# A change to a kernel

A Trainium2 kernel in raw Bass. Each change is traced through the code before it is run; then its result is given, and at the end why.

## The inputs

From the reference program:

~~~python
kernel_name = 'mk_xattn_seq_d2_seqx_r2_f3b50f'
~~~

The reference program's inputs, by name, type and shape:

~~~text
x: float32 [16, 512, 512]
ctx_1024: float32 [16, 77, 512]
mask_Bx1xSxS2_fk0: float32 [16, 1, 512, 77]
mask_1xS2_bf0: bool [1, 77]
L0_xattn_Wq: float32 [512, 512]
L0_xattn_bq: float32 [512]
L0_xattn_Wk: float32 [512, 512]
L0_xattn_bk: float32 [512]
L0_xattn_Wv: float32 [512, 512]
L0_xattn_bv: float32 [512]
L0_xattn_Wo: float32 [512, 512]
L0_xattn_bo: float32 [512]
L0_xattn_gamma: float32 [512]
L0_xattn_beta: float32 [512]
L1_xattn_m_norm_w: float32 [512]
L1_xattn_in_proj_w: float32 [512, 2320]
L1_xattn_conv_w: float32 [1280, 4]
L1_xattn_conv_b: float32 [1280]
L1_xattn_dt_bias: float32 [16]
L1_xattn_A_log: float32 [16]
L1_xattn_D_skip: float32 [16]
L1_xattn_gnorm_w: float32 [1024]
L1_xattn_out_proj_w: float32 [1024, 512]
L1_xattn_ca_ln_w: float32 [512]
L1_xattn_ca_ln_b: float32 [512]
L1_xattn_Wq: float32 [512, 512]
L1_xattn_Wk: float32 [512, 512]
L1_xattn_Wv: float32 [512, 512]
L1_xattn_Wo: float32 [512, 512]
~~~

## The kernel

This version passes the check below. Parts that the changes do not touch are left out, as marked.

~~~python
import math
from contextlib import ExitStack
import concourse.bass as bass
from concourse import mybir
F32 = mybir.dt.float32
F32R = mybir.dt.float32r
U8 = mybir.dt.uint8
ALU = mybir.AluOpType
ACT = mybir.ActivationFunctionType
AX_X = mybir.AxisListType.X
P = 128
D = 512
KT = D // P
S = 512
TQ = S // P
# ... lines 16 to 19 left out
DI = 1024
MI = DI // P
HM = 16
NS = 128
# ... lines 24 to 31 left out
    def __init__(self, sem, per=1, step=1):
        self.sem = sem
# ... lines 34 to 36 left out
class Signals:
    def __init__(self, nc, prefix):
        self.nc, self.prefix, self.sems = nc, prefix, []
    def one(self, name, per=1, step=1):
        self.sems.append(self.nc.alloc_semaphore(f"{self.prefix}_{name}"))
        return Signal(self.sems[-1], per, step)
    def dma(self, name, per=1):
        return self.one(name, per, 16)
# ... lines 45 to 51 left out
    def wait_ge(self, signal, row=0, k=None):
        count = signal.count(row, k)
        if count > self.met.get(signal.sem, 0):
            self.met[signal.sem] = count
            self.engine.wait_ge(signal.sem, count)
# ... lines 57 to 74 left out
def keys_values(nc, a, scratch):
    with ExitStack() as ctx:
        def sb(name, shape, dt=F32):
            return ctx.enter_context(nc.sbuf_tensor(f"kv_{name}", shape, dt))
        rows = a["ctxT"].shape[1] // KV_TILE
# ... lines 80 to 90 left out
        x_loaded = s.dma("x_loaded")
        wv_loaded = [[s.dma(f"wv{l}{k}_loaded") for k in range(KT)] for l in range(2)]
        wk_loaded = [s.dma(f"wk{l}_loaded") for l in range(2)]
        bk_loaded, bv_loaded = s.dma("bk_loaded"), s.dma("bv_loaded")
# ... lines 95 to 99 left out
        k0_stored, k1_stored = s.dma("k0_stored"), s.dma("k1_stored")
        v_stored = [s.dma(f"v{l}_stored") for l in range(2)]
        block = ctx.enter_context(nc.Block())
        def columns(b):
            return slice(b * KV_TILE, (b + 1) * KV_TILE)
# ... lines 105 to 126 left out
        def scalar_program(e):
            w = Waiter(e)
            for l in range(2):
                for k in range(KT):
                    w.wait_ge(wv_loaded[l][k])
                    e.activation(wv[l][0][:, k, :], wv_raw[l][:, k, :], ACT.Copy).then_inc(wv_high.sem, 1)
            def split(b):
                w.wait_ge(x_loaded, b)
                w.wait_ge(v_summed[1], b - 1)
                e.activation(x_s[0][:], x_in[:], ACT.Copy).then_inc(x_high.sem, 1)
            for t in range(rows + 1):
# ... lines 138 to 144 left out
                e.activation(v_s[1][:], ps[0:KV_TILE, 1, :], ACT.Copy).then_inc(v_ready[1].sem, 1)
                w.wait_ge(k_summed[1], b)
                w.wait_ge(k1_stored, b - 1)
                e.activation(k1s[:], ps[:, 3, 0:KT * KV_TILE].rearrange("p (m t) -> p m t", m=KT), ACT.Copy).then_inc(k1_ready.sem, 1)
        @block.vector
        def vector_program(e):
            w = Waiter(e)
            for l in range(2):
                for k in range(KT):
                    w.wait_ge(wv_loaded[l][k])
                    w.wait_ge(wv_high, 0, l * KT + k)
                    e.scalar_tensor_tensor(out=wv[l][1][:, k, :], in0=wv_raw[l][:, k, :], scalar=1.0, in1=wv[l][0][:, k, :].bitcast(F32),
                                           op0=ALU.mult, op1=ALU.subtract).then_inc(wv_low.sem, 1)
            for t in range(rows + 1):
                if t < rows:
                    w.wait_ge(x_high, t)
                    e.tensor_tensor(x_s[1][:], x_in[:], x_s[0][:].bitcast(F32), ALU.subtract).then_inc(x_low.sem, 1)
# ... lines 162 to 204 left out
def layer0(nc, a, scratch, shared, rows):
# ... lines 206 to 209 left out
    with ExitStack() as ctx:
        def sb(name, shape, dt=F32):
            return ctx.enter_context(nc.sbuf_tensor(f"l0_{name}", shape, dt))
        x_in = sb("x_in", [P, KT, S])
        xs = [sb(f"x{h}", [P, 2, KT, S], F32R) for h in "hl"]
        wq, wo = ([sb(f"{n}{h}", [P, KT, D], F32R) for h in "hl"] for n in ("wq", "wo"))
        bq, bo, gamma, beta = sb("bq", [P, KT]), sb("bo", [P, D]), sb("gamma", [P, D]), sb("beta", [P, D])
        ones = sb("ones", [C, HD0])
        win = shared[:, 0:KT * (2 * CONVD + HM - 2 * NS)].rearrange("p (k n) -> p k n", k=KT)
        norm = shared[:, win.shape[1] * win.shape[2]:win.shape[1] * win.shape[2] + KT]
        qt = sb("qt", [P, QR, S])
        kt = sb("kt", [P, 2, KT, C])
        v = sb("v", [C, 2, D])
        m_in, mf = sb("m_in", [C, S]), sb("mf", [C, 2, S])
        pt = sb("pt", [C, PR, HPT, S])
        rd, nr, cn = sb("rd", [P, S]), sb("nr", [P, S]), sb("cn", [P, S])
        cs = [sb(f"c{h}", [P, 2, KT, S], F32R) for h in "hl"]
# ... lines 227 to 229 left out
        sq = sb("sq", [P, D])
# ... lines 231 to 235 left out
        raw = {"wq": res, "wo": y}
# ... lines 237 to 239 left out
        wq_loaded, wo_loaded = ([s.dma(f"{n}{k}_loaded") for k in range(KT)] for n in ("wq", "wo"))
        wq_high, wo_high, wq_low, wo_low = (s.one(n) for n in ("wq_high", "wo_high", "wq_low", "wo_low"))
        bq_loaded, bo_loaded, gamma_loaded, beta_loaded = (s.dma(n) for n in ("bq_loaded", "bo_loaded", "gamma_loaded", "beta_loaded"))
        bq_scaled, ones_set = s.one("bq_scaled"), s.one("ones_set")
        xT_loaded = [s.dma(f"xT{k}_loaded") for k in range(KT)]
        x_high, x_low = s.one("x_high"), s.one("x_low")
        keys_loaded, values_loaded = ([s.dma(f"{n}{i}_loaded") for i in range(2)] for n in ("keys", "values"))
        mask_loaded, factor = s.dma("mask_loaded"), s.one("factor")
# ... lines 248 to 250 left out
        x_loaded, y_stored = ([s.dma(f"{n}{i}") for i in range(r)] for n, r in (("x_loaded", XR), ("y_stored", YR)))
# ... lines 252 to 254 left out
        rms_ready, rinv_log, rinv_guess, rinv_step, rinv_stored = s.one("rms_ready"), s.one("rinv_log"), s.one("rinv_guess"), s.one("rinv_step", 4), s.dma("rinv_stored")
        win_loaded, norm_loaded = s.dma("win_loaded"), s.dma("norm_loaded")
# ... lines 257 to 260 left out
        def tensor_program(e):
            w = Waiter(e)
            def score(i):
# ... lines 264 to 267 left out
                for j in range(HPT):
                    part = slice(j * HD0, (j + 1) * HD0)
                    done = e.matmul(ps[0:C, j, :], kt[part, b % 2, m, :], qt[part, i % QR, :], start=True, stop=True)
                done.then_inc(scored.sem, 1)
            def query(i):
                b, m = divmod(i, KT)
                for k in range(KT):
# ... lines 275 to 277 left out
                    done = mm3(e, ps[:, QUERY, :], [w_[:, k, m * P:(m + 1) * P] for w_ in wq], [x_[:, b % 2, k, :] for x_ in xs], k == 0, k == KT - 1)
# ... lines 279 to 291 left out
            def project(i):
                b, q = divmod(i, TQ)
                w.wait_ge(summed, i - 1)
                for k in range(KT):
                    w.wait_ge(wo_low, k)
                    w.wait_ge(c_low, b * KT + k)
                    done = mm3(e, ps[:, OUT, :], [c_[:, b % 2, k, q * P:(q + 1) * P] for c_ in cs], [w_[:, k, :] for w_ in wo], k == 0, k == KT - 1)
# ... lines 299 to 309 left out
        def scalar_program(e):
# ... lines 311 to 315 left out
            def split_x(i):
# ... lines 317 to 319 left out
                e.activation(xs[0][:, b % 2, k, :], x_in[:, k, :], ACT.Copy).then_inc(x_high.sem, 1)
            def guess(i):
# ... lines 322 to 325 left out
                e.activation(rd[:], rd[:], ACT.Exp, scale=-1.0).then_inc(guessed.sem, 1)
            def normalise(i):
                b, q = divmod(i, TQ)
                w.wait_ge(shift_ready, b)
                w.wait_ge(wo_low, KT - 1)
                w.wait_ge(y_stored[i % YR], i // YR - 1)
                w.wait_ge(squared, i - YR)
                e.activation(y[:, i % YR, :], res[:, i % RR, :], ACT.Identity, bias=shift[:, q:q + 1], scale=rstd[:, q:q + 1]).then_inc(normed.sem, 1)
            def square(i):
# ... lines 335 to 338 left out
                e.activation(sq[:], y[:, i % YR, :], ACT.Square, scale=D ** -0.5, accum_out=ms[:, q:q + 1]).then_inc(squared.sem, 1)
            def root(b, v_, y_, ready, log, guess_):
# ... lines 341 to 343 left out
                e.activation(y_[:], y_[:], ACT.Exp, scale=-0.5).then_inc(guess_.sem, 1)
            for k in range(KT):
                split_x(k)
                w.wait_ge(wq_loaded[k])
                e.activation(wq[0][:, k, :], raw["wq"][:, k, :], ACT.Copy, scale=HD0 ** -0.5).then_inc(wq_high.sem, 1)
            for t in range(END):
# ... lines 350 to 355 left out
                if t < KT:
                    w.wait_ge(wo_loaded[t])
                    e.activation(wo[0][:, t, :], raw["wo"][:, t, :], ACT.Copy, scale=1.0).then_inc(wo_high.sem, 1)
# ... lines 359 to 373 left out
                if 0 <= t - DIVIDE < SLOTS:
# ... lines 375 to 377 left out
                    e.activation(cs[0][:, b % 2, m, :], cn[:], ACT.Copy).then_inc(c_high.sem, 1)
                if 0 <= t - MASK < SLOTS:
                    i = t - MASK
                    w.wait_ge(clipped, i)
                    e.activation(pt[:, i % PR, :, :], pt[:, i % PR, :, :], ACT.Exp).then_inc(exped.sem, 1)
        @block.vector
        def vector_program(e):
            w = Waiter(e)
            def split_weight(name, k, whole, loaded, high, low, scale):
                w.wait_ge(loaded[k])
                w.wait_ge(high, k)
                e.scalar_tensor_tensor(out=whole[1][:, k, :], in0=raw[name][:, k, :], scalar=scale, in1=whole[0][:, k, :].bitcast(F32),
                                       op0=ALU.mult, op1=ALU.subtract).then_inc(low.sem, 1)
# ... lines 391 to 407 left out
            def divide(i):
# ... lines 409 to 412 left out
                e.scalar_tensor_tensor(out=nr[:], in0=nr[:], scalar=2.0, in1=rd[:], op0=ALU.subtract, op1=ALU.mult).then_inc(inverse.sem, 1)
# ... lines 414 to 421 left out
            for t in range(END):
                if t < KT:
                    split_weight("wo", t, wo, wo_loaded, wo_high, wo_low, 1.0)
                if 0 <= t - MASK < SLOTS:
# ... lines 426 to 429 left out
                    e.tensor_tensor(pt[:, i % PR, :, :], ps[0:C, 0:HPT, :], mf[:, i // KT % 2, :].unsqueeze(1).broadcast_to([C, HPT, S]), ALU.mult).then_inc(masked.sem, 1)
# ... lines 431 to 441 left out
        def gpsimd_program(e):
# ... lines 443 to 453 left out
            def split_x(i):
                b, k = divmod(i, KT)
                w.wait_ge(x_high, i)
                e.tensor_tensor(xs[1][:, b % 2, k, :], x_in[:, k, :], xs[0][:, b % 2, k, :].bitcast(F32), ALU.subtract).then_inc(x_low.sem, 1)
            for k in range(KT):
                split_x(k)
            for t in range(END):
# ... lines 461 to 470 left out
                if 0 <= t - DIVIDE - 1 < SLOTS:
# ... lines 472 to 474 left out
                    e.tensor_tensor(cs[1][:, b % 2, m, :], cn[:], cs[0][:, b % 2, m, :].bitcast(F32), ALU.subtract).then_inc(c_low.sem, 1)
# ... lines 476 to 501 left out
        def sync_program(e):
# ... lines 503 to 515 left out
            for k in range(KT):
                load_xT(k)
                e.dma_start(raw["wq"][:, k, :], wide(a["Wq0"])[:, k, :]).then_inc(wq_loaded[k].sem, 16)
            e.dma_start(bq[:], tiles(a["bq0"]), allow_slow_non_contiguous=True).then_inc(bq_loaded.sem, 16)
            load_keys(0)
            for k in range(KT):
                e.dma_start(raw["wo"][:, k, :], wide(a["Wo0"])[:, k, :]).then_inc(wo_loaded[k].sem, 16)
# ... lines 523 to 556 left out
def mamba(nc, a, scratch, shared, rows):
    ZC, XC, BC, CC, DC = 0, DI, 2 * DI, 2 * DI + NS, 2 * DI + 2 * NS
    NCONV = CONVD // P
    PER = MI + 1
    X, ZX, ST, Y, ACC = 0, 1, 2, 3, 4
    LATE = S - P
    GR = 3
    with ExitStack() as ctx:
        def sb(name, shape, dt=F32):
            return ctx.enter_context(nc.sbuf_tensor(f"mb_{name}", shape, dt))
        sb("shared", [P, SHARED])
        wi = [sb(f"wi{h}", [P, KT, DC + HM], F32R) for h in "hl"]
        wo, gw = [sb(f"wo{h}", [P, MI, D], F32R) for h in "hl"], sb("gw", [P, MI])
        cw, cb, skip = sb("cw", [P, NCONV, TAPS]), sb("cb", [P, NCONV]), sb("skip", [P, MI])
        dtb, am = sb("dtb", [HM, 1]), sb("am", [HM, 1])
        eyes = sb("eyes", [P, TQ, P])
        eye = eyes[:, 0, :]
        ones = sb("ones", [P, 1])
        d1 = sb("d1", [HM, S])
        ps = ctx.enter_context(nc.psum_tensor("mb_ps", [P, 8, 512], F32))
        s = Signals(nc, "mb")
        ctx.callback(s.clear)
        places = iter(range(0, SHARED, S))
        def part(*shape):
            n = math.prod(shape)
            start = [next(places) for _ in range(n // S)][0]
            flat = shared[:, start:start + n]
            names = " ".join("abc"[:len(shape)])
# ... lines 585 to 593 stand in the diff
        gm, cp = part(GR, 2, S), part(2, 2, LATE)
        xp, xw, hs = sb("xp", [P, 2, TQ, P]), sb("xw", [P, TQ - 1, P]), sb("hs", [P, TQ - 1, P])
        u, sq, ssq = part(2, S), sb("sq", [P, S]), sb("ssq", [P, 2, S])
        us = [sb(f"us{h}", [P, 2, S], F32R) for h in "hl"]
        bk, ct, g = sb("bk", [P, TQ, P]), sb("ct", [P, S]), sb("g", [P, S])
        v, ex, ul = sb("v", [HM, S]), sb("ex", [HM, S]), sb("ul", [HM, S])
        dtT, dg, dl = sb("dtT", [P, TQ, HM]), sb("dg", [HM, TQ, HM]), sb("dl", [P, TQ, HM])
        so = sb("so", [P, TQ])
        starts, ends = slice(0, S, P), slice(P - 1, S, P)
        SMALL = LATE
        wo_loaded, wo_high, wo_low = [s.dma(f"wo{q}_loaded") for q in range(TQ)], s.one("wo_high"), s.one("wo_low")
        ri_loaded, y_loaded = s.dma("ri_loaded"), [s.dma(f"y{q}_loaded") for q in range(TQ)]
        y_scaled, y_turned, yt_high, yt_low = (s.one(n) for n in ("y_scaled", "y_turned", "yt_high", "yt_low"))
        dt_summed, dt_biased, dt_negated, dt_exp, dt_grown = (s.one(n) for n in ("dt_summed", "dt_biased", "dt_negated", "dt_exp", "dt_grown"))
        dt_lost, dt_log, dt_fixed, dt_ready, decay = (s.one(n) for n in ("dt_lost", "dt_log", "dt_fixed", "dt_ready", "decay"))
        cb_summed, cb_tap, cb_conv, cb_ready = s.one("cb_summed", 2), s.one("cb_tap", 2), s.one("cb_conv", 6), s.one("cb_ready", 2)
        starts_kept, starts_cleared, prefix, ends_spread = (s.one(n) for n in ("starts_kept", "starts_cleared", "prefix", "ends_spread"))
        decay_stored, prefix_stored = s.dma("decay_stored"), s.dma("prefix_stored")
        decay_loaded, prefix_loaded = ([s.dma(f"{n}{i}_loaded") for i in range(r)] for n, r in (("decay", GR), ("prefix", 2)))
# ... lines 613 to 618 left out
        ssq_added, o_step, o_ready, o_stored = s.one("ssq_added"), s.one("o_step"), s.one("o_ready"), [s.dma(f"o{q}_stored") for q in range(TQ)]
        so_summed, so_ready, so_stored = s.one("so_summed"), s.one("so_ready"), s.dma("so_stored")
# ... lines 621 to 627 left out
        def batch_at(t, slot, behind=0):
            b, m = divmod(t, PER)
            return [b - behind] if m == slot and 0 <= b - behind < rows else []
        with ExitStack() as c2:
            block = c2.enter_context(nc.Block())
            @block.tensor
            def tensor_program(e):
                w = Waiter(e)
# ... lines 636 to 642 stand in the diff
                    i = b * MI + m
                    w.wait_ge(bk_ready, b)
                    w.wait_ge(xw_ready, i)
                    w.wait_ge(h_step, i - 1)
                    w.wait_ge(dtT_ready, b)
                    w.wait_ge(dl_ready, b)
                    if m == MI - 1 and b + 1 < rows:
# ... lines 650 to 653 left out
                def turn_x(b, m):
# ... lines 655 to 657 left out
                    for c in range(TQ):
                        done = e.transpose(ps[:, ZX, c * P:(c + 1) * P], xs[:, i % 3, c * P:(c + 1) * P], eye)
                    done.then_inc(x_turned.sem, 1)
                def project_x(b, m):
# ... lines 662 to 664 left out
                    else:
                        w.wait_ge(cb_conv, b, 2)
                    project(b, X, XC + m * P, P, x_summed)
                def project_z(b, m):
# ... lines 669 to 671 left out
                    else:
                        w.wait_ge(cb_conv, b)
                    project(b, ZX, ZC + m * P, P, z_summed)
                def outputs(b, m):
# ... lines 676 to 682 left out
                    for c in range(TQ):
                        for j in range(2):
                            rows_j = slice(j * 64, (j + 1) * 64)
                            done = e.matmul(ps[rows_j, Y, c * P:(c + 1) * P], xp[:, i % 2, c, rows_j], gm[:, i % GR, j, c * P:(c + 1) * P], start=True, stop=(c == 0))
                        for j in range(2 if c else 0):
                            rows_j = slice(j * 64, (j + 1) * 64)
                            done = e.matmul(ps[rows_j, Y, c * P:(c + 1) * P], hs[:, c - 1, rows_j], cp[:, i % 2, j, (c - 1) * P:c * P], start=False, stop=True)
                    done.then_inc(y_summed.sem, 1)
                def project_out(b, m, q):
                    i = b * MI + m
                    w.wait_ge(wo_low, m)
                    w.wait_ge(u_low, i)
                    if m == 0:
                        w.wait_ge(o_ready, (b - 1) * TQ + q)
                        w.wait_ge(so_ready, b - 1)
                    done = mm3(e, ps[:, ACC + q, :], [u_[:, i % 2, q * P:(q + 1) * P] for u_ in us], [w_[:, m, :] for w_ in wo], m == 0, m == MI - 1)
# ... lines 699 to 705 stand in the diff
                    elif q:
                        w.wait_ge(xp_ready, b * MI - 1)
                    else:
                        w.wait_ge(x_conv, b * MI - 1)
                    for k in range(KT):
                        done = e.transpose(ps[:, q % 2, k * P:(k + 1) * P], y[:, q, k * P:(k + 1) * P], eye)
                    done.then_inc(y_turned.sem, 1)
# ... lines 713 to 718 left out
                def turn_b(b):
                    w.wait_ge(g_ready, b)
                    for c in range(TQ):
                        done = e.transpose(ps[:, Y, c * P:(c + 1) * P], bk[:, c, :], eye)
                    done.then_inc(b_turned.sem, 1)
                def turn_small(b):
# ... lines 725 to 727 left out
                    e.matmul(ps[:, ST, SMALL + TQ * HM:SMALL + 2 * TQ * HM], ones[0:HM, :].broadcast_to([HM, P]), dg[:], start=True, stop=True)
                    for c in range(TQ):
                        done = e.transpose(ps[:, ST, SMALL + c * HM:SMALL + (c + 1) * HM], v[:, c * P:(c + 1) * P], eye[0:HM, 0:HM])
                    done.then_inc(small_turned.sem, 1)
                def total_squares(b):
                    w.wait_ge(ssq_added, b * MI + MI - 1)
                    w.wait_ge(o_ready, b * TQ)
                    for c in range(TQ):
                        done = e.matmul(ps[:, ACC, c:c + 1], ssq[:, b % 2, c * P:(c + 1) * P], ones[:], start=True, stop=True)
                    done.then_inc(so_summed.sem, 1)
                for t in SLOTS:
# ... lines 739 to 744 left out
                    for b in batch_at(t, 1):
                        gram(b)
                    for q in range(TQ):
                        for b in made_ready(t):
                            turn_y(b, q)
                        if q == 2:
                            for b in batch_at(t, 1):
# ... lines 752 to 758 left out
                    for b in batch_at(t, 0):
                        turn_small(b)
                    for b in batch_at(t, 3, 1):
                        total_squares(b)
                    for b in made_ready(t):
# ... lines 764 to 766 left out
                        project(b, ST, DC, HM, dt_summed)
                        project(b, ZX, BC, P, cb_summed)
            @block.scalar
            def scalar_program(e):
                w = Waiter(e)
                def scale_y(b, q):
                    w.wait_ge(ri_loaded, b)
                    w.wait_ge(y_loaded[q], b)
                    e.activation(y[:, q, :], y[:, q, :], ACT.Copy, scale=ri[:, q:q + 1]).then_inc(y_scaled.sem, 1)
                def split_y(b, q):
                    w.wait_ge(y_turned, b * TQ + q)
                    w.wait_ge(z_summed, b * MI - 1)
                    e.activation(yt[0][:, :, q * P:(q + 1) * P], ps[:, q % 2, :].rearrange("p (k t) -> p k t", k=KT), ACT.Copy).then_inc(yt_high.sem, 1)
                def tap_cb(b, n):
                    j = ((CC, BC)[n] - XC) // P
                    w.wait_ge(cb_summed, b, n)
                    w.wait_ge(x_ready, b * MI - 2 + n)
                    e.activation(cv[:, n, :], ps[:, (X, ZX)[n], :], ACT.Identity, bias=cb[:, j:j + 1], scale=cw[:, j, TAPS - 1:TAPS]).then_inc(cb_tap.sem, 1)
                def finish_cb(b, n):
                    w.wait_ge(cb_conv, b, 3 * n + 2)
                    if n:
                        w.wait_ge(st_summed, b * MI - 1)
                    else:
                        w.wait_ge(cp_ready, b * MI - 1)
                    e.activation((ct[:], bk[:].rearrange("p c n -> p (c n)"))[n], cv[:, n, :], ACT.Silu).then_inc(cb_ready.sem, 1)
                def split_u(b, m):
# ... lines 793 to 795 left out
                    e.activation(us[0][:, i % 2, :], u[:, i % 2, :], ACT.Copy).then_inc(u_high.sem, 1)
# ... lines 797 to 800 left out
                    e.activation(sq[:] if m else ssq[:, b % 2, :], u[:, i % 2, :], ACT.Square).then_inc(u_squared.sem, 1)
                def tap_x(b, m):
# ... lines 803 to 808 left out
                    e.activation(cv[:, m % 2, :], ps[:, X, :], ACT.Identity, bias=cb[:, m:m + 1], scale=cw[:, m, TAPS - 1:TAPS]).then_inc(x_tap.sem, 1)
                def finish_x(b, m):
# ... lines 811 to 814 left out
                    e.activation(xs[:, i % 3, :], cv[:, m % 2, :], ACT.Silu).then_inc(x_ready.sem, 1)
                def finish_z(b, m):
                    i = b * MI + m
                    w.wait_ge(z_summed, i)
                    w.wait_ge(u_ready, i - 3)
                    e.activation(sz[:, i % 3, :], ps[:, ZX, :], ACT.Silu).then_inc(z_ready.sem, 1)
                e.dma_start(gw[:], tiles(a["gnorm1"]), allow_slow_non_contiguous=True).then_inc(small_loaded.sem, 16)
                e.dma_start(cb[:], tiles(a["cb"]), allow_slow_non_contiguous=True).then_inc(small_loaded.sem, 16)
# ... lines 823 to 845 stand in the diff
                        w.wait_ge(xp_ready, b * MI - 1)
                        e.activation(dtT[:], ps[:, ST, SMALL:SMALL + TQ * HM].rearrange("p (c h) -> p c h", c=TQ), ACT.Copy).then_inc(dtT_ready.sem, 1)
                        w.wait_ge(h_step, b * MI - 1)
                        e.activation(dl[:], ps[:, ST, SMALL + TQ * HM:SMALL + 2 * TQ * HM].rearrange("p (c h) -> p c h", c=TQ), ACT.Copy).then_inc(dl_ready.sem, 1)
                    for b in batch_at(t, 4, 1):
                        w.wait_ge(so_summed, b)
                        w.wait_ge(so_stored, b - 1)
                        e.activation(so[:], ps[:, ACC, 0:TQ], ACT.Copy).then_inc(so_ready.sem, 1)
# ... lines 854 to 857 left out
                    for b in batch_at(t, 1):
                        w.wait_ge(g_summed, b)
                        w.wait_ge(gm_ready, b * MI - 1)
                        e.activation(g[:], ps[:, Y, :], ACT.Copy).then_inc(g_ready.sem, 1)
                        w.wait_ge(b_turned, b)
                        e.activation(bk[:], ps[:, Y, :].rearrange("p (c n) -> p c n", c=TQ), ACT.Copy).then_inc(bk_ready.sem, 1)
                    for b in batch_at(t, 3, 1):
                        for q in range(TQ):
                            w.wait_ge(o_step, b * MI + MI - 1)
                            if b + 1 < rows:
                                w.wait_ge(y_turned, (b + 1) * TQ + q)
                            e.activation(y[:, q, :], ps[:, ACC + q, :], ACT.Copy).then_inc(o_ready.sem, 1)
# ... lines 870 to 881 stand in the diff
                        e.activation(ex[:], ex[:], ACT.Exp).then_inc(dt_exp.sem, 1)
                        w.wait_ge(dt_lost, b)
                        e.activation(ul[:], ul[:], ACT.Ln).then_inc(dt_log.sem, 1)
                        tap_cb(b, 1)
            @block.vector
            def vector_program(e):
                w = Waiter(e)
                def convolve(row, first, bank, j, ring, tap, tap_row, tap_k, conv):
                    for n in range(1, TAPS):
                        k = TAPS - 1 - n
                        if n == 1:
                            w.wait_ge(tap, tap_row, tap_k)
                        else:
                            w.wait_ge(conv, row, first + n - 2)
                        e.scalar_tensor_tensor(out=cv[:, ring, n:S], in0=ps[:, bank, 0:S - n], scalar=cw[:, j, k:k + 1],
                                               in1=cv[:, ring, n:S], op0=ALU.mult, op1=ALU.add).then_inc(conv.sem, 1)
                def join(b, m):
# ... lines 899 to 903 left out
                    e.scalar_tensor_tensor(out=u[:, i % 2, :], in0=xs[:, i % 3, :], scalar=skip[:, m:m + 1], in1=ps[:, Y, :], op0=ALU.mult, op1=ALU.add).then_inc(w_ready.sem, 1)
                def carry(b, m):
# ... lines 906 to 909 left out
                    for c in range(1, TQ - 1):
                        w.wait_ge(h_step, i, c - 1)
                        w.wait_ge(dl_ready, b)
                        for j in range(2):
                            cols = slice(j * 64, (j + 1) * 64)
# ... lines 915 to 917 left out
                def weigh_x(b, m):
# ... lines 919 to 923 left out
                    e.tensor_tensor(xp[:, i % 2, :, :].rearrange("p c (j d) -> p c j d", j=2),
                                    ps[:, ZX, :].rearrange("p (c j d) -> p c j d", c=TQ, j=2),
                                    dtT[:, :, 2 * m:2 * m + 2].unsqueeze(3).broadcast_to([P, TQ, 2, 64]), ALU.mult).then_inc(xp_ready.sem, 1)
                def scan(b, m, j):
                    i = b * MI + m
                    w.wait_ge(decay_loaded[i % GR], i // GR)
                    e.tensor_tensor_scan(gm[:, i % GR, j, :], gm[:, i % GR, j, :], eyes[:].rearrange("p c t -> p (c t)"), 0.0, ALU.mult, ALU.add).then_inc(l_ready.sem, 1)
                def split_u(b, m):
                    i = b * MI + m
                    w.wait_ge(u_high, i)
                    w.wait_ge(o_step, i - 2)
                    e.tensor_tensor(us[1][:, i % 2, :], u[:, i % 2, :], us[0][:, i % 2, :].bitcast(F32), ALU.subtract).then_inc(u_low.sem, 1)
                def split_y(b, q):
                    cols = slice(q * P, (q + 1) * P)
                    w.wait_ge(yt_high, b * TQ + q)
                    e.tensor_tensor(yt[1][:, :, cols], ps[:, q % 2, :].rearrange("p (k t) -> p k t", k=KT),
# ... lines 940 to 969 stand in the diff
                        e.memset(ex[:, starts], 0.0).then_inc(starts_cleared.sem, 1)
                        w.wait_ge(starts_cleared, b)
                        w.wait_ge(prefix_stored, b - 1)
                        e.tensor_tensor_scan(ul[:], ex[:], d1[:], 0.0, ALU.mult, ALU.add).then_inc(prefix.sem, 1)
                        w.wait_ge(prefix, b)
                        w.wait_ge(small_turned, b - 1)
                        e.tensor_tensor(dg[:], eye[0:HM, 0:HM].unsqueeze(1).broadcast_to([HM, TQ, HM]),
                                        ul[:, ends].unsqueeze(2).broadcast_to([HM, TQ, HM]), ALU.mult).then_inc(ends_spread.sem, 1)
# ... lines 978 to 982 left out
                            scan(b, m, j)
                    if t < 0:
                        split_y(0, 0)
                        split_y(0, 1)
                    for b, m in tile_of(t):
                        i = b * MI + m
                        convolve(i, 0, X, m, m % 2, x_tap, i, None, x_conv)
# ... lines 990 to 995 stand in the diff
                        e.tensor_scalar(v[:], ps[0:HM, ST, :], dtb[:, 0:1], None, ALU.add).then_inc(dt_biased.sem, 1)
                        w.wait_ge(dt_biased, b)
                        w.wait_ge(decay_stored, b - 1)
                        w.wait_ge(starts_kept, b - 1)
                        e.scalar_tensor_tensor(out=ex[:], in0=v[:], scalar=-1.0, in1=v[:], op0=ALU.mult, op1=ALU.min).then_inc(dt_negated.sem, 1)
                        w.wait_ge(dt_exp, b)
                        w.wait_ge(prefix_stored, b - 1)
                        w.wait_ge(ends_spread, b - 1)
# ... lines 1004 to 1011 stand in the diff
                def gate(b, m):
                    i = b * MI + m
                    w.wait_ge(w_ready, i)
                    w.wait_ge(z_ready, i)
                    e.tensor_tensor(u[:, i % 2, :], u[:, i % 2, :], sz[:, i % 3, :], ALU.mult).then_inc(u_ready.sem, 1)
                def weigh_state(b, m, j):
                    i = b * MI + m
                    cols = slice(j * 64, (j + 1) * 64)
# ... lines 1020 to 1029 left out
                def weigh_c(b, m, j):
# ... lines 1031 to 1033 left out
                    e.tensor_tensor(cp[:, i % 2, j, :], ct[:, P:S], cp[:, i % 2, j, :], ALU.mult).then_inc(cp_ready.sem, 1)
                for t in SLOTS:
# ... lines 1036 to 1041 left out
                    for b, m in tile_of(t - 3):
                        i = b * MI + m
                        w.wait_ge(u_squared, i)
                        if m:
                            e.tensor_tensor(ssq[:, b % 2, :], ssq[:, b % 2, :], sq[:], ALU.add).then_inc(ssq_added.sem, 1)
# ... lines 1047 to 1049 left out
            def sync_program(e):
                w = Waiter(e)
                def load_y(b):
                    w.wait_ge(y_scaled, b * TQ - 1)
                    w.wait_ge(wo_low, MI - 1 if b else -1)
                    e.dma_start(ri[:], scratch["rinv"][b]).then_inc(ri_loaded.sem, 16)
                    for q in range(TQ):
                        w.wait_ge(y_turned, (b - 1) * TQ + q)
                        w.wait_ge(o_stored[q], b - 2)
                        e.dma_start(y[:, q, :], scratch["y"][b, :, q, :]).then_inc(y_loaded[q].sem, 16)
                def spread_rows(b, m):
                    i = b * MI + m
                    w.wait_ge(decay_stored, b)
                    w.wait_ge(y_summed, i - GR)
                    e.dma_start(gm[:, i % GR, :, :], scratch["decay"][b, 2 * m:2 * m + 2, :].unsqueeze(0).broadcast_to([P, 2, S])).then_inc(decay_loaded[i % GR].sem, 16)
                    w.wait_ge(prefix_stored, b)
                    w.wait_ge(y_summed, i - 2)
                    e.dma_start(cp[:, i % 2, :, :], scratch["prefix"][b, 2 * m:2 * m + 2, P:S].unsqueeze(0).broadcast_to([P, 2, LATE])).then_inc(prefix_loaded[i % 2].sem, 16)
                def load_wo(m):
# ... lines 1069 to 1077 stand in the diff
                for m in range(TQ):
                    load_wo(m)
                for t in SLOTS:
                    for b in batch_at(t, 0):
                        w.wait_ge(starts_cleared, b)
                        e.dma_start(scratch["decay"][b], ex[:]).then_inc(decay_stored.sem, 16)
                        w.wait_ge(prefix, b)
                        e.dma_start(scratch["prefix"][b], ul[:]).then_inc(prefix_stored.sem, 16)
                    for b, m in tile_of(t):
                        spread_rows(b, m)
                        if m == TQ and b + 1 < rows:
                            load_y(b + 1)
                    for m in range(2 * t + TQ, min(2 * t + TQ + 2, MI)) if t >= 0 else ():
                        load_wo(m)
                    for b in batch_at(t, 3, 1):
# ... lines 1093 to 1095 left out
                    for b in batch_at(t, 4, 1):
                        w.wait_ge(so_ready, b)
                        e.dma_start(scratch["ssq"][b], so[:]).then_inc(so_stored.sem, 16)
# ... lines 1099 to 1101 left out
def layer1(nc, a, scratch, out, rows):
# ... lines 1103 to 1106 left out
    with ExitStack() as ctx:
        def sb(name, shape, dt=F32):
            return ctx.enter_context(nc.sbuf_tensor(f"l1_{name}", shape, dt))
        wq, wo = ([sb(f"{n}{h}", [P, KT, D], F32R) for h in "hl"] for n in ("wq", "wo"))
        qb = sb("qb", [P, KT])
        eye = sb("eye", [P, P])
# ... lines 1113 to 1116 left out
        xt = [sb(f"x{n}", [P, 2, KT, S], F32R) for n in "hl"]
        qt = sb("qt", [P, 2, KT, S])
# ... lines 1119 to 1122 left out
        pt = sb("pt", [C, 2, 2, KT, S])
        cs = [sb(f"c{n}", [P, 2, KT, S], F32R) for n in "hl"]
# ... lines 1125 to 1131 left out
        raw = {"wq": qt[:, 0, :, :], "wo": qt[:, 1, :, :]}
        XN, QU, SC, PT, VA, OU = 0, 1, 2, 4, 6, 7
        s = Signals(nc, "l1")
        lw_loaded, lb_loaded, kmask_loaded, eye_loaded = (s.dma(n) for n in ("lw_loaded", "lb_loaded", "kmask_loaded", "eye_loaded"))
        wq_loaded, wo_loaded = ([s.dma(f"{n}{k}_loaded") for k in range(KT)] for n in ("wq", "wo"))
        wq_high, wo_high, wq_low, wo_low = (s.one(n) for n in ("wq_high", "wo_high", "wq_low", "wo_low"))
        qb_summed, qb_ready, lw_scaled = s.one("qb_summed"), s.one("qb_ready"), s.one("lw_scaled")
        mask_float, keep_ready, neg_ready = (s.one(n) for n in ("mask_float", "keep_ready", "neg_ready"))
        ss_loaded, keys_loaded = s.dma("ss_loaded"), s.dma("keys_loaded")
        o_loaded, y_loaded = ([s.dma(f"{n}{i}_loaded") for i in range(IR)] for n in "oy")
        h_stored = [s.dma(f"h{i}_stored") for i in range(HR)]
        rest_loaded, stored = ([s.dma(f"{n}{i}") for i in range(LR)] for n in ("rest_loaded", "stored"))
        values_loaded = [s.dma(f"values{i}_loaded") for i in range(2)]
# ... lines 1145 to 1155 left out
        def tensor_program(e):
# ... lines 1157 to 1160 left out
            for m in range(KT):
                for k in range(KT):
                    done = e.matmul(ps[:, QU, m:m + 1], raw["wq"][:, k, m * P:(m + 1) * P], lb[:, k:k + 1], start=(k == 0), stop=(k == KT - 1))
            done.then_inc(qb_summed.sem, 1)
            def score(i):
# ... lines 1166 to 1169 left out
                for m in range(KT):
                    for j in range(2):
                        part = slice(j * HD1, (j + 1) * HD1)
                        done = e.matmul(ps[:, SC + j, m * C:(m + 1) * C], qt[part, b % 2, m, q * P:(q + 1) * P], km[part, b % 2, m, :], start=True, stop=True)
                done.then_inc(scored.sem, 1)
            def spread_weights(i):
                w.wait_ge(weighted, i)
                w.wait_ge(p_ready, 2 * i - 1)
                for j in range(2):
                    for m in range(KT):
                        done = e.transpose(ps[0:C, PT + j, m * P:(m + 1) * P], sc[:, i % SR, j, m, :], eye[:])
                    done.then_inc(p_turned.sem, 1)
            def turn(i):
# ... lines 1183 to 1185 left out
                for k in range(KT):
                    done = e.transpose(ps[:, XN, k * P:(k + 1) * P], xn[:, i % NR, k * P:(k + 1) * P], eye[:])
# ... lines 1188 to 1206 left out
            def project(i):
                b, q = divmod(i, TQ)
                w.wait_ge(c_low, last(b))
                w.wait_ge(wo_low, KT - 1)
                w.wait_ge(out_ready, i - 1)
                for k in range(KT):
                    done = mm3(e, ps[:, OU, :], [c_[:, b % 2, k, q * P:(q + 1) * P] for c_ in cs], [w_[:, k, :] for w_ in wo], k == 0, k == KT - 1)
# ... lines 1214 to 1228 left out
        def scalar_program(e):
# ... lines 1230 to 1234 left out
            def root(b, v_, y_, ready, log, guess):
# ... lines 1236 to 1238 left out
                e.activation(y_[:], y_[:], ACT.Exp, scale=-0.5).then_inc(guess.sem, 1)
# ... lines 1240 to 1247 left out
            for t in range(END):
                if 0 <= t - TURN < SLOTS:
# ... lines 1250 to 1253 left out
                    e.activation(xt[0][:, b % 2, :, q * P:(q + 1) * P], ps[:, XN, :].rearrange("p (k t) -> p k t", k=KT), ACT.Copy).then_inc(xt_high.sem, 1)
                if 0 <= t - SPREAD < SLOTS:
                    i = t - SPREAD
                    b, q = divmod(i, TQ)
                    for j in range(2):
                        w.wait_ge(p_turned, 2 * i + j)
                        w.wait_ge(valued, last(b - 2))
                        e.activation(pt[:, b % 2, j, :, q * P:(q + 1) * P], ps[0:C, PT + j, :].rearrange("c (m t) -> c m t", m=KT), ACT.Copy).then_inc(p_ready.sem, 1)
                if 0 <= t - SCORE < SLOTS:
# ... lines 1263 to 1265 left out
                    for j in range(2):
                        for m in range(KT):
                            done = e.activation(sc[:, i % SR, j, m, :], sc[:, i % SR, j, m, :], ACT.Exp, bias=mx[:, i % SR, j, m:m + 1],
# ... lines 1269 to 1272 left out
                if 0 <= t - NORM < SLOTS:
# ... lines 1274 to 1277 left out
                    e.activation(xn[:, i % NR, :], h[:, i % HR, :], ACT.Identity, bias=shift[:, q:q + 1], scale=rstd[:, q:q + 1]).then_inc(normed.sem, 1)
                if t < SLOTS and t % TQ == TQ - 1:
                    root_h(t // TQ)
                if t < KT:
                    w.wait_ge(wq_loaded[t])
                    e.activation(wq[0][:, t, :], raw["wq"][:, t, :], ACT.Copy, scale=lw[:, t:t + 1]).then_inc(wq_high.sem, 1)
                if KT <= t < 2 * KT:
                    w.wait_ge(wo_loaded[t - KT])
                    e.activation(wo[0][:, t - KT, :], raw["wo"][:, t - KT, :], ACT.Copy, scale=1.0).then_inc(wo_high.sem, 1)
                if 0 <= t - QUERY < SLOTS:
# ... lines 1288 to 1291 left out
                    w.wait_ge(wo_low if b % 2 else wq_low, KT - 1)
                    e.activation(qt[:, b % 2, m, :], ps[:, QU, :], ACT.Identity, bias=qb[:, m:m + 1]).then_inc(q_ready.sem, 1)
                if 0 <= t - VALUE < SLOTS:
# ... lines 1295 to 1298 left out
                    e.activation(cs[0][:, b % 2, m, :], ps[:, VA, :], ACT.Copy).then_inc(c_high.sem, 1)
        @block.vector
        def vector_program(e):
# ... lines 1302 to 1325 left out
            for t in range(END):
# ... lines 1327 to 1352 left out
                if 0 <= t - TURN < SLOTS:
                    i = t - TURN
                    b, q = divmod(i, TQ)
                    cols = slice(q * P, (q + 1) * P)
                    w.wait_ge(xt_high, i)
                    e.tensor_tensor(xt[1][:, b % 2, :, cols], ps[:, XN, :].rearrange("p (k t) -> p k t", k=KT),
                                    xt[0][:, b % 2, :, cols].bitcast(F32), ALU.subtract).then_inc(xt_low.sem, 1)
# ... lines 1360 to 1381 left out
                if t < KT:
                    w.wait_ge(wq_high, t)
                    e.scalar_tensor_tensor(out=wq[1][:, t, :], in0=raw["wq"][:, t, :], scalar=lw[:, t:t + 1], in1=wq[0][:, t, :].bitcast(F32),
                                           op0=ALU.mult, op1=ALU.subtract).then_inc(wq_low.sem, 1)
# ... lines 1386 to 1388 left out
                if KT <= t < 2 * KT:
                    k = t - KT
                    w.wait_ge(wo_high, k)
                    e.scalar_tensor_tensor(out=wo[1][:, k, :], in0=raw["wo"][:, k, :], scalar=1.0, in1=wo[0][:, k, :].bitcast(F32),
                                           op0=ALU.mult, op1=ALU.subtract).then_inc(wo_low.sem, 1)
# ... lines 1394 to 1398 left out
                if 0 <= t - VALUE < SLOTS:
# ... lines 1400 to 1402 left out
                    e.tensor_tensor(cs[1][:, b % 2, m, :], ps[:, VA, :], cs[0][:, b % 2, m, :].bitcast(F32), ALU.subtract).then_inc(c_low.sem, 1)
# ... lines 1404 to 1421 left out
        def sync_program(e):
# ... lines 1423 to 1428 left out
            def load_squares(b):
                w.wait_ge(vu_ready, b - 1)
                e.dma_start(ss[:], scratch["ssq"][b]).then_inc(ss_loaded.sem, 16)
# ... lines 1432 to 1440 left out
            for k in range(KT):
                e.dma_start(raw["wq"][:, k, :], wide(a["Wq1"])[:, k, :]).then_inc(wq_loaded[k].sem, 16)
            e.dma_start(eye[:], a["eye"]).then_inc(eye_loaded.sem, 16)
            for k in range(KT):
                e.dma_start(raw["wo"][:, k, :], wide(a["Wo1"])[:, k, :]).then_inc(wo_loaded[k].sem, 16)
# ... lines 1446 to 1473 left out
def build(nc, a, out):
    rows = a["x"].shape[0]
    tokens = a["ctxT"].shape[1]
    shapes = {"k0": [KT, P, tokens], "k1": [KT, P, tokens], "v0": [tokens, D], "v1": [tokens, D],
              "y": [rows, P, TQ, D], "o": [rows, P, TQ, D], "h": [rows, P, TQ, D], "decay": [rows, HM, S], "prefix": [rows, HM, S], "rinv": [rows, P, TQ], "ssq": [rows, P, TQ]}
    scratch = {n: nc.dram_tensor(f"scratch_{n}", s, F32).ap() for n, s in shapes.items()}
    keys_values(nc, a, scratch)
    with nc.sbuf_tensor("shared", [P, SHARED], F32) as shared:
# ... lines 1482 to 1485 left out
def kernel(**inputs):
# ... lines 1487 to 1492 left out
    arrays = {
# ... lines 1494 to 1500 left out
        "eye": np.eye(P, dtype=np.float32),
# ... lines 1502 to 1510 left out
~~~

## The check

Each version is built for the chip and then run in the instruction-level simulator with its race detector on. The run must end, and the outputs must be finite and agree with the reference within bounds. A version can fail by a data race, a semaphore race, a deadlock, NaN or inf, wrong values, a read of memory that it has not written, or a refusal by the build. The simulator fills memory that was never written with NaN and refuses most reads of bytes that still belong to an earlier tile.

## Change 1, to the kernel above

~~~diff
--- before.py
+++ after.py
@@ -585,9 +585,10 @@
             return flat.rearrange(f"p ({names}) -> p {names}", **dict(zip("abc", shape)))
         raw = shared[:, 0:KT * (DC + HM)].rearrange("p (k n) -> p k n", k=KT)
         nw = shared[:, KT * (DC + HM):KT * (DC + HM) + KT]
-        small_loaded, eyes_loaded = s.dma("small_loaded", 5), s.dma("eyes_loaded", TQ)
+        small_loaded, eyes_loaded = s.dma("small_loaded", 5), [s.dma(f"eyes{c}_loaded") for c in range(TQ)]
         dtb_loaded, am_loaded = s.dma("dtb_loaded"), s.dma("am_loaded")
-        wi_high, wi_low, am_exp, am_ready = s.one("wi_high"), s.one("wi_low"), s.one("am_exp"), s.one("am_ready")
+        PARTS = (slice(BC, DC + HM), slice(XC, BC), slice(ZC, XC))
+        wi_high, wi_low, am_exp, am_ready = s.one("wi_high", KT), s.one("wi_low", KT), s.one("am_exp"), s.one("am_ready")
         y, ri = sb("y", [P, TQ, D]), sb("ri", [P, TQ])
         yt = [sb(f"y{h}", [P, KT, S], F32R) for h in "hl"]
         cv, xs, sz = part(2, S), part(3, S), part(3, S)
@@ -636,7 +637,7 @@
                 def project(b, bank, column, width, summed):
                     w.wait_ge(yt_low, b * TQ + TQ - 1)
                     for k in range(KT):
-                        w.wait_ge(wi_low, k)
+                        w.wait_ge(wi_low, 0 if column >= BC else 1 if column >= XC else 2, k)
                         done = mm3(e, ps[0:width, bank, :], [w_[:, k, column:column + width] for w_ in wi], [y_[:, k, :] for y_ in yt], k == 0, k == KT - 1)
                     done.then_inc(summed.sem, 1)
                 def state(b, m):
@@ -699,7 +700,7 @@
                     if q == TQ - 1:
                         done.then_inc(o_step.sem, 1)
                 def turn_y(b, q):
-                    w.wait_ge(eyes_loaded)
+                    w.wait_ge(eyes_loaded[0])
                     w.wait_ge(y_scaled, b * TQ + q)
                     if q >= 2:
                         w.wait_ge(yt_low, b * TQ + q - 2)
@@ -823,23 +824,18 @@
                 for j in range(2):
                     e.dma_start(skip[j * 64:(j + 1) * 64, :], a["skip"].rearrange("(m j) -> j m", j=2)[j:j + 1, :].broadcast_to([64, MI]),
                                 allow_slow_non_contiguous=True).then_inc(small_loaded.sem, 16)
-                for k in range(KT):
-                    e.activation(wi[0][:, k, :], raw[:, k, :], ACT.Copy, scale=nw[:, k:k + 1]).then_inc(wi_high.sem, 1)
-                    if k == 1:
-                        for q in range(TQ):
-                            scale_y(0, q)
-                w.wait_ge(am_loaded)
-                e.activation(am[:], am[:], ACT.Exp).then_inc(am_exp.sem, 1)
-                w.wait_ge(small_loaded)
+                def split_weights(n):
+                    for k in range(KT):
+                        e.activation(wi[0][:, k, PARTS[n]], raw[:, k, PARTS[n]], ACT.Copy, scale=nw[:, k:k + 1]).then_inc(wi_high.sem, 1)
+                split_weights(0)
+                for q in range(TQ):
+                    scale_y(0, q)
                 for t in SLOTS:
-                    for m in range(2 * t, min(2 * t + 2, MI)) if t >= 0 else ():
-                        w.wait_ge(wo_loaded[m % TQ], m // TQ)
-                        e.activation(wo[0][:, m, :], y[:, m % TQ, :], ACT.Copy, scale=gw[:, m:m + 1]).then_inc(wo_high.sem, 1)
                     for b in batch_at(t, 0):
-                        finish_cb(b, 0)
                         w.wait_ge(dt_ready, b)
                         w.wait_ge(am_ready)
                         e.activation(ex[:], v[:], ACT.Exp, scale=am[:, 0:1]).then_inc(decay.sem, 1)
+                        finish_cb(b, 0)
                         finish_cb(b, 1)
                     for b in batch_at(t, 1):
                         w.wait_ge(small_turned, b)
@@ -870,12 +866,23 @@
                     for b in made_ready(t):
                         for q in range(TQ):
                             split_y(b, q)
+                        if t < 0:
+                            split_weights(1)
+                            w.wait_ge(small_loaded)
                         tap_cb(b, 0)
+                        if t < 0:
+                            split_weights(2)
+                            w.wait_ge(am_loaded)
+                            e.activation(am[:], am[:], ACT.Exp).then_inc(am_exp.sem, 1)
                     for b, m in tile_of(t):
-                        if m >= TQ and b + 1 < rows:
-                            scale_y(b + 1, m - TQ)
                         finish_x(b, m)
                         finish_z(b, m)
+                        if m >= MI - 2 and b + 1 < rows:
+                            for q in range(2 * (m - MI + 2), 2 * (m - MI + 2) + 2):
+                                scale_y(b + 1, q)
+                    for m in range(2 * t, min(2 * t + 2, MI)) if t >= 0 else ():
+                        w.wait_ge(wo_loaded[m % TQ], m // TQ)
+                        e.activation(wo[0][:, m, :], y[:, m % TQ, :], ACT.Copy, scale=gw[:, m:m + 1]).then_inc(wo_high.sem, 1)
                     for b in made_ready(t):
                         w.wait_ge(dt_negated, b)
                         e.preload_act_table_set("natural_log_exp_and_others")
@@ -940,30 +947,25 @@
                                     yt[0][:, :, cols].bitcast(F32), ALU.subtract).then_inc(yt_low.sem, 1)
                 e.memset(ones[:], 1.0)
                 e.memset(d1[:], 0.0)
-                for k in range(KT):
-                    w.wait_ge(wi_high, k)
-                    e.scalar_tensor_tensor(out=wi[1][:, k, :], in0=raw[:, k, :], scalar=nw[:, k:k + 1],
-                                           in1=wi[0][:, k, :].bitcast(F32), op0=ALU.mult, op1=ALU.subtract).then_inc(wi_low.sem, 1)
-                w.wait_ge(am_exp)
-                e.tensor_scalar(am[:], am[:], -1.0, None, ALU.mult).then_inc(am_ready.sem, 1)
-                for loaded in (small_loaded, eyes_loaded, dtb_loaded):
-                    w.wait_ge(loaded)
+                def split_weights(n):
+                    for k in range(KT):
+                        w.wait_ge(wi_high, n, k)
+                        e.scalar_tensor_tensor(out=wi[1][:, k, PARTS[n]], in0=raw[:, k, PARTS[n]], scalar=nw[:, k:k + 1],
+                                               in1=wi[0][:, k, PARTS[n]].bitcast(F32), op0=ALU.mult, op1=ALU.subtract).then_inc(wi_low.sem, 1)
+                split_weights(0)
                 for t in SLOTS:
-                    for m in range(2 * t, min(2 * t + 2, MI)) if t >= 0 else ():
-                        w.wait_ge(wo_high, m)
-                        e.scalar_tensor_tensor(out=wo[1][:, m, :], in0=y[:, m % TQ, :], scalar=gw[:, m:m + 1], in1=wo[0][:, m, :].bitcast(F32),
-                                               op0=ALU.mult, op1=ALU.subtract).then_inc(wo_low.sem, 1)
                     for b in batch_at(t, 0):
                         w.wait_ge(dt_log, b)
                         e.tensor_tensor(ul[:], ul[:], ex[:], ALU.subtract).then_inc(dt_fixed.sem, 1)
                         w.wait_ge(dt_fixed, b)
                         e.scalar_tensor_tensor(out=v[:], in0=v[:], scalar=0.0, in1=ul[:], op0=ALU.max, op1=ALU.add).then_inc(dt_ready.sem, 1)
+                    for b in batch_at(t, 0):
+                        convolve(b, 3, ZX, (BC - XC) // P, 1, cb_tap, b, 1, cb_conv)
                     for b, m in tile_of(t - 3):
                         join(b, m)
                     for b, m in tile_of(t - 2):
                         carry(b, m)
                     for b in batch_at(t, 0):
-                        convolve(b, 3, ZX, (BC - XC) // P, 1, cb_tap, b, 1, cb_conv)
                         w.wait_ge(decay, b)
                         e.tensor_copy(d1[:, starts], ex[:, starts]).then_inc(starts_kept.sem, 1)
                         w.wait_ge(starts_kept, b)
@@ -990,6 +992,10 @@
                     for b in made_ready(t):
                         split_y(b, 2)
                         split_y(b, 3)
+                        if t < 0:
+                            split_weights(1)
+                            for loaded in (small_loaded, *eyes_loaded, dtb_loaded):
+                                w.wait_ge(loaded)
                         convolve(b, 0, X, (CC - XC) // P, 0, cb_tap, b, 0, cb_conv)
                         w.wait_ge(dt_summed, b)
                         w.wait_ge(small_turned, b - 1)
@@ -1004,8 +1010,16 @@
                         e.tensor_scalar(ul[:], ex[:], 1.0, None, ALU.add).then_inc(dt_grown.sem, 1)
                         w.wait_ge(dt_grown, b)
                         e.scalar_tensor_tensor(out=ex[:], in0=ul[:], scalar=1.0, in1=ex[:], op0=ALU.subtract, op1=ALU.subtract).then_inc(dt_lost.sem, 1)
+                        if t < 0:
+                            w.wait_ge(am_exp)
+                            e.tensor_scalar(am[:], am[:], -1.0, None, ALU.mult).then_inc(am_ready.sem, 1)
+                            split_weights(2)
                     for b, m in tile_of(t - 3):
                         split_u(b, m)
+                    for m in range(2 * t, min(2 * t + 2, MI)) if t >= 0 else ():
+                        w.wait_ge(wo_high, m)
+                        e.scalar_tensor_tensor(out=wo[1][:, m, :], in0=y[:, m % TQ, :], scalar=gw[:, m:m + 1], in1=wo[0][:, m, :].bitcast(F32),
+                                               op0=ALU.mult, op1=ALU.subtract).then_inc(wo_low.sem, 1)
             @block.gpsimd
             def gpsimd_program(e):
                 w = Waiter(e)
@@ -1069,9 +1083,10 @@
                     w.wait_ge(y_turned, m % TQ)
                     w.wait_ge(wo_low, m - TQ)
                     e.dma_start(y[:, m % TQ, :], wide(a["Wout"])[:, m, :]).then_inc(wo_loaded[m % TQ].sem, 16)
-                load_y(0)
                 for c in range(TQ):
-                    e.dma_start(eyes[:, c, :], a["eye"]).then_inc(eyes_loaded.sem, 16)
+                    e.dma_start(eyes[:, c, :], a["eye"]).then_inc(eyes_loaded[c].sem, 16)
+                    if c == 0:
+                        load_y(0)
                 e.dma_start(cw[:], a["cw"].rearrange("(j p) k -> p j k", p=P)).then_inc(small_loaded.sem, 16)
                 e.dma_start(dtb[:], a["dtb"].rearrange("(n a) -> n a", a=1)).then_inc(dtb_loaded.sem, 16)
                 e.dma_start(am[:], a["alog"].rearrange("(n a) -> n a", a=1)).then_inc(am_loaded.sem, 16)
~~~

### Trace

1. Hunks in order.
 - Signals: `eyes_loaded` becomes four semaphores; `PARTS` cuts the weight columns in three; `wi_high` and `wi_low` get `per` KT.
 - `project`: waits on `wi_low` by part and k.
 - `turn_y`: waits `eyes_loaded[0]`.
 - Scalar prologue: part 0 only, then `scale_y(0, q)`; the `am` exp and the `small_loaded` wait move; the decay exp goes before `finish_cb(b, 0)`.
 - Scalar loop: part 1 before `tap_cb(b, 0)`, part 2 after it; `scale_y(b + 1, ...)` and the `wo[0]` split move.
 - Vector prologue: part 0 only; the `wo[1]` split moves; the `cb` convolution with ring 1 moves ahead of `join` and `carry`.
 - Vector, t < 0: part 1 before `convolve(b, 0, X, ...)`; `am_ready` and part 2 after `dt_lost`.
 - Sync: the first eye load goes ahead of `load_y(0)`.

2. Constants. DI = 1024 and NS = 128, so ZC = 0, XC = 1024, BC = 2048, CC = 2176, DC = 2304, and DC + HM = 2320. `PARTS` is 2048:2320, 1024:2048 and 0:1024. They cover 0:2320 with no gap or overlap. Each part gives KT = 4 increments, 12 in all on each signal.

3. Are the part counts consistent between producers and consumers? `cb_conv` has per 6 and is waited with `(b, 3 * n + 2)`, so the second argument is a row and the third an index in it. `w.wait_ge(wi_high, n, k)` then means 4n + k + 1. For n = 0, k = 0 it is 1; for n = 1, k = 2 it is 7; for n = 2, k = 3 it is 12. Scalar issues parts 0, 1, 2 in that order, and vector too. `project` with column DC, BC or CC picks row 0, an x column row 1, a z column row 2. Widths stay inside their parts: CC + 128 = 2304, DC + 16 = 2320. This closes.

4. Eyes. `turn_y` reads `eye = eyes[:, 0, :]`, loaded by the c = 0 DMA, whose own semaphore `eyes_loaded[0]` is waited to 16. A shared semaphore could not tell which DMA had finished; a separate one can. The scan reads all four, and vector waits for `*eyes_loaded` at t < 0, before the loop body that scans. Other eye reads in printed tensor code follow `turn_y` or vector results. This closes.

5. Does the new split order deadlock? Scalar's part 1 waits for nothing new: `raw` was loaded before. Tensor's projections into the B, C and dt banks need row 0 of `wi_low`, which vector gives before its loop. `split_y` comes before vector's part 1, which needs scalar's part 1; scalar issues that before `tap_cb(0, 0)`. `am_exp` is issued before scalar waits on `dt_negated`, and vector waits for it after `dt_lost`. No cycle appears in these lines.

6. How long must `raw` now live? It is a view of `shared`: `raw = shared[:, 0:KT * (DC + HM)]`, columns 0 to 9279, with k = 0 at 0:2320 and k = 1 at 2320:4640. `nw` is 9280:9284. The first `part` call, `cv, xs, sz = part(2, S), part(3, S), part(3, S)`, draws from `places = iter(range(0, SHARED, S))`. So `cv` is columns 0:1024, `xs` 1024:2560, `sz` 2560:4096. Next `gm` is 4096:7168, `cp` 7168:8704 and `u` 8704:9728. All of them lie over `raw`, and `u` over `nw` as well. Reuse is safe only once every reader of the covered bytes is done.

7. What did the old order rely on? Scalar and vector read all of `raw` in their prologues, and the first projection waited `wi_low` for k = 3, that is all four splits on vector. `tap_cb` waits `cb_summed`, so its write into `cv` followed all raw reads.

8. New order on scalar at the t < 0 trip, b = 0:
 - `split_weights(1)` reads `raw[:, k, 1024:2048]`.
 - `tap_cb(0, 0)` writes `cv[:, 0, :]`, which is shared 0:512.
 - `split_weights(2)` then reads `raw[:, 0, 0:1024]`, which is shared 0:1024.
 The write of `tap_cb(0, 0)` falls on `raw[:, 0, 0:512]`, the z weights of k = 0, before the first read of them. Is there anything that saves these bytes elsewhere? `wi[0][:, 0, 0:512]` is written only by part 2, from `raw`. Nothing does.

9. Could the projection wait still protect them? `project` for column CC uses `0 if column >= BC`, and so requires only row 0 of `wi_low`, count 4. It says nothing of part 2. Part 2 is after the tap in scalar's own program, so no wait could put it before.

10. Is the scalar read after the write ordered at all? Between `tap_cb(0, 0)` and part 2's first activation there is no wait. The Trainium skill's vector page states that a same-engine read-after-write needs a semaphore, with a stale ScalarE result among its measured cases. The passing kernel also waits on its own engine's signals, as in `w.wait_ge(starts_kept, b)`. The tap's write and the part 2 read therefore have no completion order.

11. Other engine. Vector's `convolve(b, 0, X, (CC - XC) // P, 0, cb_tap, b, 0, cb_conv)` waits for `cb_tap` = 1 and then writes `cv[:, 0, n:S]`, for n = 1, 2, 3: shared 1:512, 2:512, 3:512. Scalar, having issued that tap, goes on to `e.activation(wi[0][:, 0, PARTS[2]], raw[:, 0, PARTS[2]], ...)`, which reads shared 0:1024. It waits on neither `cb_conv` nor any other vector signal. The write and the read overlap in shared 1:512 with nothing between them. This is a cross-engine race on every schedule, since neither completion is waited for by the other.

12. A second pair. After `dt_lost`, scalar does the `Ln` and `tap_cb(0, 1)`, writing `cv[:, 1, :]` = shared 512:1024. Vector, after `dt_lost`, runs `split_weights(2)`, whose k = 0 step reads `raw[:, 0, 0:1024]`. `tap_cb(0, 1)` waits `cb_summed` and `x_ready` only; `wi_low` row 2 is not needed. Another unordered pair.

13. Remaining places. `xs` from `finish_x(0, 0)` covers part 1 columns of k = 0, but `x_summed` requires row 1 of `wi_low`. The `wo` splits moved later keep their `wo_high` and `wo_loaded` waits. The wait of `load_wo` on `wo_low` is unchanged. Nothing here is met before steps 10 and 11.

14. Weighing. Even without a detector, z weights of k = 0 would hold tap or convolution values, which gives wrong outputs at the end. The unordered accesses to shared 0:512 come first, at the t < 0 trip, and are certain in the program's order. The forecast is a data race, with wrong values the fallback.

Verdict before the run: it fails with a data race (chance of passing: 3 in 100).

### Result

The version failed with a data race.

~~~text
RaceCondition: Single-core race (core 0)
READ(shared) without proper synchronization with prior op WRITE(shared) which is Activation instruction #649, but this READ is only synchronized with Activation instructions through #644.
Prior Instruction I-18571 : ACT Activation wait:S[mb_cb_summed]>=1 out=[dt.float32@shared_set:[[10240, 128], [1, 512]]] in=[dt.float32@mb_ps_set:[[4096, 128], [1, 512]], dt.float32@mb_cb_set+9:[[10, 128], [1, 1]], dt.float32@mb_cw_set+39:[[40, 128], [1, 1]], 0] func=ActivationFunctionType.Identity  update:S[mb_cb_tap]++1
Current Instruction I-18572 : ACT Activation out=[dt.float32r@mb_wih_set:[[9280, 128], [1, 1024]]] in=[dt.float32@shared_set:[[10240, 128], [1, 1024]], 0, dt.float32@shared_set+9280:[[10240, 128], [1, 1]], 0] func=ActivationFunctionType.Copy  update:S[mb_wi_high]++1
~~~

## Trying a fix

Step 10 found this pair: #649, I-18571, is `tap_cb(0, 0)` writing shared 0:512; I-18572 is the first part 2 read, of shared 0:1024. A wait alone leaves tap values there. `cv` must leave the z columns; over x columns of k = 0 it needs `wi_low` count 5.

~~~diff
--- before.py
+++ after.py
@@ -592,8 +592,8 @@
         y, ri = sb("y", [P, TQ, D]), sb("ri", [P, TQ])
         yt = [sb(f"y{h}", [P, KT, S], F32R) for h in "hl"]
-        cv, xs, sz = part(2, S), part(3, S), part(3, S)
+        u, cv, xs, sz = part(2, S), part(2, S), part(3, S), part(3, S)
         gm, cp = part(GR, 2, S), part(2, 2, LATE)
         xp, xw, hs = sb("xp", [P, 2, TQ, P]), sb("xw", [P, TQ - 1, P]), sb("hs", [P, TQ - 1, P])
-        u, sq, ssq = part(2, S), sb("sq", [P, S]), sb("ssq", [P, 2, S])
+        sq, ssq = sb("sq", [P, S]), sb("ssq", [P, 2, S])
         us = [sb(f"us{h}", [P, 2, S], F32R) for h in "hl"]
         bk, ct, g = sb("bk", [P, TQ, P]), sb("ct", [P, S]), sb("g", [P, S])
@@ -870,4 +870,5 @@
                             split_weights(1)
                             w.wait_ge(small_loaded)
+                            w.wait_ge(wi_low, 1, 0)
                         tap_cb(b, 0)
                         if t < 0:
~~~

`cv` becomes shared 1024:2048, exactly part 1 of k = 0, which both engines have read at count 5; part 2 stays intact, curing step 12 too. Vector reaches that count before it waits for `cb_tap`, so no cycle. Space stays 9728 of 10240. `xs`, `sz`, `gm` and `cp` shift onto other weights, and `cp` onto `nw`; their first writes likely follow part 2. Left-out waits are the main risk. Chance of passing: 84 in 100.

The patched version passed the check.

The run confirms that `u` at shared 0:1024 and `cv` at 1024:2048, with count 5 of `wi_low`, leave no fault that the check finds; it was not run on a chip. This cures the fault: the z columns survive the tap. The new wait covers a real overlap, at the price of holding the first tap until vector's first part 1 split. Whether the wait alone is needed was not tested. The forecast guessed at left-out waits for the first writes of `xs`, `sz`, `gm` and `cp`.

## Why change 1 failed

The rule comes from the code: a view laid over weights may be written only after the last read of the bytes it covers, on both engines. In the passing kernel, the tap waited on `cb_summed`. Its projection waited on `wi_low` for every k, and each split then covered all columns.

A chip would be harmed (not run): by program order the z weights are overwritten before they are read, so a wait between the two would not help.

The trace in hindsight. Step 8 decided it, and step 10 named the exact pair that the message reports; both hold. The result bears out step 10 on the check's side: it reports a scalar read after a scalar write with no wait between them. The pairs of steps 11 and 12 are not named by the message; they follow from the code and were not run alone. The patched version has neither: `cv` still lies over `raw`, but only over the x columns of k = 0, which part 2 does not read.

To carry over. When a weight split is cut into parts and some are moved past the first compute, compute the column range of every buffer laid over the raw weights and check that its first write still comes after the last read, on both engines, of the bytes it covers.
